# A change to a kernel

A Trainium2 kernel in raw Bass. Each change is traced through the code before it is run; then its result is given, and at the end why.

## The inputs

The reference program's inputs, by name, type and shape:

~~~text
x: float32 [3125, 256]
src: int32 [100000]
dst: int32 [100000]
edge_attr_3: float32 [100000, 3]
edge_attr_4: float32 [100000, 4]
edge_attr_8: float32 [100000, 8]
edge_weight: float32 [100000]
L0_gnn_W6: float32 [256, 256]
L0_gnn_b6: float32 [256]
L0_gnn_W7: float32 [256, 256]
L0_gnn_b7: float32 [256]
L0_gnn_Wp: float32 [256, 256]
L0_gnn_bp: float32 [256]
L1_gnn_w1_s: float32 [64, 64]
L1_gnn_w1_v: float32 [64, 64]
L1_gnn_wsc_s: float32 [64, 64]
L1_gnn_wsc_v: float32 [64, 64]
L1_gnn_w2_s: float32 [128, 64]
L1_gnn_w2_v: float32 [128, 64]
L1_gnn_fc_w1: float32 [8, 64]
L1_gnn_fc_w2: float32 [64, 64]
L1_gnn_fc_w3: float32 [64, 256]
L1_gnn_g_s: float32 [64]
L1_gnn_g_v: float32 [64]
L2_gnn_W: float32 [256, 256]
L2_gnn_a_src: float32 [8, 32]
L2_gnn_a_dst: float32 [8, 32]
L2_gnn_edge_W: float32 [256, 3]
L2_gnn_edge_b: float32 [256]
L2_gnn_bias: float32 [256]
L3_gnn_W: float32 [256, 256]
L3_gnn_b: float32 [256]
~~~

## The kernel

This version passes the check below. Parts that the changes do not touch are left out, as marked.

~~~python
from contextlib import ExitStack
import numpy as np
import concourse.bass as bass
from concourse import mybir
F32, I32, BF16 = mybir.dt.float32, mybir.dt.int32, mybir.dt.bfloat16
ALU, ACT, AX = mybir.AluOpType, mybir.ActivationFunctionType, mybir.AxisListType
def up(n, m):
    return -(-n // m) * m
P = 128
N, E, D = 3125, 100000, 256
NB = -(-N // P)
NPAD = NB * P
LAST = N - (NB - 1) * P
BJ = 16
EJ = up(-(-E // P), BJ)
EF = E - (P - 1) * EJ
PADS = EJ - EF
H, HD = 8, 32
MUL = 64
NCD = up((E + (P - 1) * NB) // P, 8)
GS = 2
NUS = up((E + (GS * P - 1) * NB) // (GS * P), 16)
NCS = NUS * GS
RD, RS = 8, 16
# ... lines 25 to 27 left out
TW = D + H
# ... lines 29 to 34 left out
    def n(self, k):
        return self.base + k
# ... lines 37 to 41 left out
    def s(self, c, ring):
        return self.sems[c % ring]
    def n(self, c, ring):
        return self.base[c % ring] + 16 * (c // ring + 1)
# ... lines 46 to 56 left out
def program(nc, t, out):
    with ExitStack() as ctx:
        v, a, pe, g, sp = nc.vector, nc.scalar, nc.tensor, nc.gpsimd, nc.sync
# ... lines 60 to 70 left out
        def dram(name, shape, dt=F32):
# ... lines 72 to 74 left out
        ps = [ctx.enter_context(nc.psum_tensor(f"bank{i}", [P, 512], F32))[:, :] for i in range(8)]
        rec_d_dram, rec_s_dram = dram("rec_d", (P * NCD + PADS, RD)), dram("rec_s", (P * NCS + PADS, RS))
# ... lines 77 to 82 left out
        din_dram = dram("din_dram", (NB, P))
# ... lines 84 to 87 left out
        ident, iota = sb("ident", P), sb("iota", P)
        lane = sb("lane", 1)
        rec_d = sb("rec_d_sb", NCD * RD)
        big = sb("big", NCS * RS)
        acc = sb("acc", 2 * NCD * H)
# ... lines 93 to 95 left out
        deg_d, deg_s = sb("deg_d", 2 * NB), sb("deg_s", 2 * NB)
# ... lines 97 to 104 left out
        def cut(buf, at, n, *dims):
            r = buf[:, at:at + n]
            if len(dims) == 2:
                r = r.rearrange("p (a b) -> p a b", a=dims[0])
            if len(dims) == 3:
                r = r.rearrange("p (a b c) -> p a b c", a=dims[0], b=dims[1])
            return r
# ... lines 112 to 119 left out
        def by_rank(table):
            rows_in = table.shape[0] - PADS
            return table[0:rows_in].rearrange("(p c) r -> p (c r)", p=P)
        v_step, a_step = signal("vector_step"), signal("scalar_step")
        def then_v(ins):
            ins.then_inc(v_step.s, 1)
            v_step.over(1)
            v.wait_ge(v_step.s, v_step.n(0))
        def drained(ins):
            v.drain()
# ... lines 130 to 134 left out
        def meet():
            for eng in (v, a, pe, g):
                eng.drain().then_inc(met.s, 1)
# ... lines 138 to 159 left out
        scattered_s, scattered_d, deg_kept = signal("scattered_s"), signal("scattered_d"), signal("degrees_kept")
# ... lines 161 to 203 left out
        earlier = ring[:, o:o + 4 * BJ]
# ... lines 205 to 225 left out
        ones, before = small[:, 0:P], small[:, P:2 * P]
# ... lines 227 to 239 left out
        DIN = 9600
        def prepare_pool():
# ... lines 242 to 248 left out
            g.memset(pad_s.rearrange("p (c r) -> p c r", r=RS)[:, :, S_SL], -1.0).then_inc(made.s, 1)
# ... lines 250 to 276 left out
        def load_lanes(buf, name, j0, nj, landed):
            for p0, part in lane_rows(name, j0, nj):
                sp.dma_start(buf[p0:p0 + part.shape[0], 0:part.shape[1]], part).then_inc(landed.s, 16)
        def prepare_sync():
# ... lines 281 to 287 left out
            sp.dma_start(rec_s_dram[0:P * NCS].rearrange("(p n c) r -> p n (c r)", p=P, n=RS),
                         rows(pad_s, RS, NCS)).then_inc(prefilled.s, 16)
# ... lines 290 to 298 left out
            sp.dma_start(key_dram[6 * P:EJ], turned_key[0:EJ - 6 * P, 6 * P:7 * P]).then_inc(key_out.s, 16)
            sp.wait_ge(key_out.s, 32)
            for b in range(NBATCH):
                if b >= 2:
                    sp.wait_ge(bcast_used.s, bcast_used.n(b - 1))
                sp.dma_start(bcast[b % 2].rearrange("p j e -> p (j e)"),
                             key_dram[b * BJ:(b + 1) * BJ].rearrange("(o j) p -> o (j p)", o=1)
                             .to_broadcast([P, BJ * P])).then_inc(bcast_in.s(b, 2), 16)
# ... lines 307 to 312 left out
        def prepare_scalar():
# ... lines 314 to 316 left out
            for part in range(QUARTERS):
                js = slice(part * EH, (part + 1) * EH)
                landed += 16 * 3 * (3 if part * EH < EF else 2)
                a.wait_ge(attrs_in.s, landed)
                a.copy(stage_s[:, js, S_SH:S_SH + 4], ea4_raw).then_inc(attrs_staged.s, 1)
                a.copy(stage_s[:, js, S_EA:S_EA + 8], ea8_raw).then_inc(attrs_staged.s, 1)
                a.copy(stage_d[:, js, D_EA:D_EA + 3], ea3_raw).then_inc(attrs_staged.s, 1)
                a.copy(stage_d[:, js, D_W], w_raw[:, js]).then_inc(attrs_staged.s, 1)
            for b in range(NBATCH):
                a.wait_ge(step_done.s, step_done.n(b + 1))
                a.copy(snap[b % 2].rearrange("p j k -> p (j k)"), ps[2 + b % 2][:, 0:(BJ + 1) * NB]
                       ).then_inc(prefix_kept.s, 1)
                for half in range(2):
                    ins = a.copy(lane_hot[b % 2][half].rearrange("p j e -> p (j e)"), hot_bank[half])
# ... lines 331 to 356 left out
        def rank_tensor(b):
# ... lines 358 to 363 left out
            pe.matmul(bank[:, 0:nk * NB].rearrange("p (j k) -> p j k", j=nk), ident, rows(carry, nk, NB),
# ... lines 365 to 371 left out
            for half in range(2):
                for q in range(HT):
                    ins = pe.transpose(hot_bank[half][:, q * P:(q + 1) * P], hot_lo[b % 2][:, half * HT + q, :],
# ... lines 375 to 384 left out
        def prepare_tensor():
# ... lines 386 to 388 left out
            for q in range(7):
                width = min(P, EJ - q * P)
                ins = pe.transpose(key_bank[q // 4][0:width, (q % 4) * P:(q % 4 + 1) * P],
                                   key_f[:, q * P:q * P + width], ident)
# ... lines 393 to 422 left out
        def block_starts_vector():
# ... lines 424 to 426 left out
            drained(v.tensor_scalar(base, firsts, float(GS * P), None, ALU.mult))
        def block_places_vector(b):
            js = slice(b * BJ, (b + 1) * BJ)
# ... lines 430 to 436 left out
            table_rows(0, js, b, NCS)
        def count_vector(k, b):
            js, hi = slice(b * BJ, (b + 1) * BJ), hot_hi[2 + k]
            v.tensor_tensor(cnt_lo[b % 2][k], rows(iota_p, BJ, P), lanes(key_lo[k][:, js], BJ, P), ALU.is_equal)
            drained(v.tensor_tensor(hi, rows(iota_p[:, 0:NB], BJ, NB), lanes(key_hi[k][:, js], BJ, NB), ALU.is_equal))
            v.tensor_tensor(cnt_w[b % 2][k], hi.rearrange("p j (o k) -> p j o k", o=1).to_broadcast([P, BJ, 4, NB]),
                            w_part[:, :, js].rearrange("p s (j o) -> p j s o", o=1).to_broadcast([P, BJ, 4, NB]),
# ... lines 444 to 448 left out
        def unit_starts(unit, counted_edges, ends):
            drained(v.tensor_scalar(units_i, counted_edges, float(unit - 1), None, ALU.add))
            drained(v.tensor_scalar(units_i, units_i, unit.bit_length() - 1, None, ALU.logical_shift_right))
            drained(v.tensor_copy(units, units_i))
            drained(v.tensor_tensor_scan(ends, units, zeros.to_broadcast([P, NB]), 0.0, ALU.add, ALU.add))
            drained(v.tensor_tensor(firsts, ends, units, ALU.subtract))
        def start_vector():
            drained(v.tensor_copy(nodes, deg_d_first[:, NB:2 * NB]))
            v.drain().then_inc(totals.s, 1)
            v.wait_ge(offsets_in.s, 1)
            unit_starts(P, ps[0][:, 5 * NB:6 * NB], ends_d)
            drained(v.tensor_scalar(start, firsts, float(P), None, ALU.mult))
            v.tensor_tensor(start, start, ps[0][:, 4 * NB:5 * NB], ALU.add).then_inc(start_ready.s, 1)
        def rank_vector(b):
            js = slice(b * BJ, (b + 1) * BJ)
# ... lines 464 to 475 left out
        def rows_vector(b):
            v.drain()
# ... lines 478 to 482 left out
            table_rows(1, slice(b * BJ, (b + 1) * BJ), b, NCD)
        def table_rows(k, js, b, chunks):
# ... lines 485 to 490 left out
            if padded < BJ:
                n = BJ - padded
                drained(v.tensor_scalar(place[:, 0:n], iota[:, 0:n], float(P * chunks + b * BJ + padded - EF), pad_lane,
                                       ALU.add, ALU.mult))
                drained(v.tensor_tensor(place_hi[:, padded:BJ], place_hi[:, padded:BJ], place[:, 0:n], ALU.add))
            v.scalar_tensor_tensor(out=row_of[k][:, js], in0=place_lo, scalar=float(chunks), in1=place_hi,
                                   op0=ALU.mult, op1=ALU.add).then_inc(rows_ready.s, 1)
        def bucket_numbers(nb, j, number, ends, out_i):
# ... lines 499 to 501 left out
            return v.tensor_scalar(out_i[:, 0:j], bucket_of[:, 0:j], float(nb - 1), None, ALU.min)
        def count_fields_vector():
# ... lines 504 to 517 left out
            v.drain().then_inc(fields_staged.s, 1)
        def prepare_vector():
            for buf in (src_i, dst_i):
                v.memset(buf[:, EF:EJ], 4095)
            v.memset(w_raw[:, EF:EJ], 0.0)
            v.drain().then_inc(consts.s, 1)
# ... lines 524 to 529 left out
            v.tensor_scalar(ident, iota, lane[:, 0:1], None, ALU.is_equal)
            v.tensor_scalar(before, iota, lane[:, 0:1], None, ALU.is_gt)
            v.tensor_scalar(at_or_behind, iota, lane[:, 0:1], -1.0, ALU.is_le, ALU.mult)
            v.tensor_scalar(pad_lane, lane, float(P - 1), None, ALU.is_equal)
# ... lines 534 to 536 left out
            v.drain().then_inc(consts.s, 1)
# ... lines 538 to 543 left out
            v.drain().then_inc(consts.s, 1)
# ... lines 545 to 548 left out
            v.drain().then_inc(fields_staged.s, 1)
            block_starts_vector()
            v.wait_ge(key_turned.s, 1)
            for q in range(7):
                width = min(P, EJ - q * P)
# ... lines 554 to 567 left out
                        count_vector(k, b - 2)
            v.wait_ge(counted_used.s, 2)
            degrees_vector(0, deg_s)
            degrees_vector(1, deg_d_first)
            start_vector()
            for b in range(NBATCH + 3):
                if b < NBATCH:
                    rank_vector(b)
                if b >= 3:
                    rows_vector(b - 3)
            v.wait_ge(number_made.s, 2)
            bucket_numbers(NB, JS, number_s, ends_s, bucket_i).then_inc(numbers_ready.s, 1)
            v.drain()
            bucket_numbers(NB, JD, number_d, ends_d, block_i).then_inc(numbers_ready.s, 1)
# ... lines 582 to 588 stand in the diff
        o += 2 * P
        h1 = cut(acc, o, 2 * 512, 2, 512)
# ... lines 591 to 605 stand in the diff
        rec_turned, rec_kept = signal("rec_turned"), signal("rec_kept")
        first_done, first_act = signal("first_done"), signal("first_act")
        second_done, second_act = signal("second_done"), signal("second_act")
        third_done, w_kept = signal("third_done"), signal("w_kept")
# ... lines 610 to 626 stand in the diff
                             t["L1_gnn_fc_w1"]).then_inc(fc_in.s, 16)
            for k in range(2):
                sp.dma_start(fc2[k * MUL:(k + 1) * MUL, k * MUL:(k + 1) * MUL],
                             t["L1_gnn_fc_w2"]).then_inc(fc_in.s, 16)
# ... lines 631 to 636 stand in the diff
                        sp.wait_ge(rec_turned.s, n - 2)
                        sp.wait_ge(w_kept.s, 8 * (n - 2))
                    sp.dma_start(rec_b[:, n % 3, :], by_rank(rec_s_dram)[:, n * P:(n + 1) * P]
                                 ).then_inc(rec_b_in.s(n, 3), 16)
                i = n - 2
                if i >= 0:
# ... lines 643 to 711 stand in the diff
                    i = c // 8
# ... lines 713 to 719 stand in the diff
                    a.wait_ge(third_done.s, c + 1)
                    if k == 0:
# ... lines 722 to 741 stand in the diff
        table_out, col_turned, col_kept = signal("table_out"), signal("col_turned"), signal("col_kept")
        col_product, col_ended = signal("col_product"), signal("col_ended")
        var_ready, root_ready = signal("var_ready"), signal("root_ready")
        table_ready, weights_in = signal("table_ready"), signal("weights_in")
        stats = ring[:, 5000:5000 + NB * 6].rearrange("p (b s) -> p b s", s=6)
        mv = ring[:, 5200:5200 + NB * 2].rearrange("p (b s) -> p b s", s=2)
        rstd = ring[:, 5300:5300 + NB]
        def root_scalar(buf):
            a.wait_ge(var_ready.s, var_ready.n(1))
            a.activation(buf, buf, ACT.Sqrt).then_inc(root_ready.s, 1)
            var_ready.over(1)
        def reciprocal_of_root(buf):
            v.wait_ge(root_ready.s, root_ready.n(1))
# ... lines 755 to 769 left out
        def write_table(table, view):
            sp.wait_ge(table_ready.s, table_ready.n(1))
            sp.dma_start(table.rearrange("(b p) k -> p b k", p=P), view).then_inc(table_out.s, 16)
            table_ready.over(1)
            table_out.over(16)
# ... lines 775 to 778 left out
        def linear_tensor(view, weight, width=D):
            for n in range(NB + 2):
                if n < NB:
                    if n >= 4:
                        pe.wait_ge(col_kept.s, col_kept.n(n - 3))
                    for k in range(2):
                        ins = pe.transpose(ps[n % 4][:, k * P:(k + 1) * P], view[:, n, k * P:(k + 1) * P], ident)
# ... lines 786 to 795 left out
        def linear_keep(b):
# ... lines 797 to 799 left out
            a.copy(turned[:, b % 4, :], ps[b % 4][:, 0:D]).then_inc(col_kept.s, 1)
# ... lines 801 to 813 left out
        x_zeroed, x_in, rec_in = signal("x_zeroed"), signal("x_in"), signal("rec_in")
        hot_made, din_picked, normed = signal("hot_made"), signal("din_picked"), signal("normed")
        norm_squared, norm_rooted = signal("norm_squared"), signal("norm_rooted")
        weighed, summed, added = signal("weighed"), signal("summed"), signal("added")
# ... lines 818 to 821 left out
        staged = cut(big, 0, NB * TW, NB, TW)
        acc0 = cut(acc, 0, NB * D, NB, D)
        xg = cut(big, NB * TW, RG * TW, RG, TW)
        onehot = cut(acc, NB * D, 16 * P, 16, P)
# ... lines 826 to 829 left out
        row_parts = [acc[:, NB * D + k * 3 * NT * P // 2:NB * D + (k + 1) * 3 * NT * P // 2].bitcast(BF16)
# ... lines 831 to 837 left out
        def rows_tensor():
            pe.wait_ge(rec_in.s, 16)
            for f, where in enumerate(row_fields):
                for g_i in range(NT):
                    c0 = last_chunk(g_i)
                    ins = pe.transpose(ps[2 * f + g_i // 4][:, g_i % 4 * P:(g_i % 4 + 1) * P],
                                       recd3[:, c0:c0 + P, where], ident)
                ins.then_inc(rows_turned.s, 1)
        def rows_vector_parts():
            for f in range(4):
# ... lines 848 to 862 left out
                v.drain().then_inc(rows_split.s, 1)
# ... lines 864 to 874 left out
        def first_sync():
# ... lines 876 to 881 left out
            sp.dma_start(rec_d, by_rank(rec_d_dram)).then_inc(rec_in.s, 16)
# ... lines 883 to 888 left out
        def first_pool():
            g.wait_ge(table_out.s, table_out.n(0))
            g.wait_ge(rec_in.s, 16)
            for c in range(NCD):
                if c >= RG and c % 2 == 0:
                    g.wait_ge(summed.s, summed.n((c - RG) // 2 + 1))
# ... lines 895 to 898 left out
        def first_vector():
# ... lines 900 to 905 left out
            v.wait_ge(rec_in.s, 16)
            rows_vector_parts()
            v.wait_ge(din_in.s, 16)
            blk1, blk2 = Numbers(v, regs_v, blk_d_row, NB - 1), Numbers(v, regs_v2, blk_d_row, NB - 1)
            for n in range(NCD + 24):
# ... lines 911 to 918 left out
                if 0 <= c < NCD:
# ... lines 920 to 924 left out
                    ins = v.tensor_tensor(picked[:, c % 8, :], dst_hot[i % 4][:, c % 8, :],
                                          acc[:, bass.ds(blk2.at(c) * P + DIN, P)], ALU.mult)
# ... lines 927 to 944 left out
                if c >= 0:
                    if c % 2 == 0:
                        v.wait_ge(summed.s, summed.n(c // 2 + 1))
                    if c >= 1:
                        v.wait_ge(added.s, added.n(c))
                    here = acc[:, bass.ds(blk1.at(c) * D, D)]
                    v.tensor_tensor(here, here, half_bank(c), ALU.add).then_inc(added.s, 1)
        def first_scalar():
            for n in range(NCD + 12):
# ... lines 954 to 960 left out
                if c >= 0:
# ... lines 962 to 965 left out
                    if c >= 16 and c % 2 == 0:
                        a.wait_ge(summed.s, summed.n(c // 2 - 7))
                    ins = a.mul(onehot[:, c % 16, :], dst_hot[c // 8 % 4][:, c % 8, :], norm[:, c:c + 1])
                    if c % 2 == 1:
                        ins.then_inc(weighed.s, 1)
        def half_bank(c):
            return ps[c // 2 % 8][:, c % 2 * D:c % 2 * D + D]
        def first_tensor():
            rows_tensor()
            pe.wait_ge(rows_split.s, 4)
            for c in range(NCD):
                pe.wait_ge(gathered.s(c, RG), gathered.n(c, RG))
                if c % 2 == 0:
                    pe.wait_ge(weighed.s, weighed.n(c // 2 + 1))
                    if c >= 16:
                        pe.wait_ge(added.s, added.n(c - 14))
                pe.matmul(half_bank(c), onehot[:, c % 16, :], xg[:, c % RG, 0:D], start=True, stop=True)
                if c % 2 == 1:
                    pe.drain().then_inc(summed.s, 1)
        first_sync()
        first_pool()
        first_vector()
        first_scalar()
        first_tensor()
        gathered.over(NCD, RG)
        weighed.over(NCD // 2)
# ... lines 992 to 1006 stand in the diff
        hg = cut(ring, 0, R2 * D, R2, D)
        hot20 = cut(acc, NB * D, 20 * P, 20, P)
        def gather_pool(slot, table, index, count, ring_len):
            g.wait_ge(table_out.s, table_out.n(0))
            for c in range(count):
                if c >= ring_len and c % 2 == 0:
                    g.wait_ge(summed.s, summed.n((c - ring_len) // 2 + 1))
                g.indirect_dma_start(
                    out=slot[:, c % ring_len, :], out_offset=None, in_=table,
                    in_offset=bass.IndirectOffsetOnAxis(ap=index(c), axis=0)).then_inc(gathered.s(c, ring_len), 16)
# ... lines 1017 to 1023 stand in the diff
                    ins = v.tensor_scalar(hot20[:, n % 20, :], iota, recd3[:, n, D_DL:D_DL + 1], norm[:, n:n + 1],
# ... lines 1025 to 1059 stand in the diff
            load(wsc[:, MUL:2 * MUL], t["L1_gnn_wsc_v"])
            load(w2[:, 0:MUL], t["L1_gnn_w2_s"])
# ... lines 1062 to 1071 stand in the diff
        added.over(NCD // 2)
        meet()
        h7 = acc0
        linear_tensor(acc0, w7)
        linear_scalar()
        then_v(relu_bias_vector(h7, b7))
        linear_over()
        meet()
        def residual_vector():
            for b in range(NB):
                v.wait_ge(col_product.s, col_product.n(b + 1))
                v.tensor_tensor(x3[:, b, :], x3[:, b, :], ps[4 + b % 4][:, 0:D], ALU.add).then_inc(col_ended.s, 1)
                v.wait_ge(col_ended.s, col_ended.n(b + 1))
                ins = v.tensor_tensor(x3[:, b, :], x3[:, b, :], bp, ALU.add)
# ... lines 1086 to 1093 left out
        acc1 = cut(acc, 0, NB * 512, NB, 512)
        turned1 = cut(ring, 0, 1024, 2, 512)
        neg_sl = norm[:, 0:NCS]
        keys_kept = signal("keys_kept")
        def vector_parts(bank, b):
            for q in range(4):
                part = x3[:, b, 0:MUL] if q == 0 else x3[:, b, MUL + q - 1:4 * MUL:3]
                ins = pe.transpose(bank[0:MUL, q * P:(q + 1) * P], part, ident)
# ... lines 1102 to 1123 left out
        def y_scalar():
            for b in range(NB):
# ... lines 1126 to 1128 left out
                a.copy(turned1[0:MUL, b % 2, :], ps[b % 2][0:MUL, :]).then_inc(col_kept.s, 1)
        def y_vector():
            v.wait_ge(rec_in.s, 32)
# ... lines 1132 to 1141 left out
            v.drain().then_inc(table_ready.s, 1)
# ... lines 1143 to 1148 left out
        v.wait_ge(table_out.s, table_out.n(0))
# ... lines 1150 to 1160 left out
        assert o <= ring.shape[1]
# ... lines 1162 to 1169 left out
        wq_in = again(fc_in, 16 * 18)
        def third_sync():
# ... lines 1172 to 1178 left out
            for c in range(NCS):
# ... lines 1180 to 1187 left out
        def third_pool():
            for n in range(NCS + 6):
                if n < NCS:
# ... lines 1191 to 1200 left out
        def third_scalar():
            a.wait_ge(keys_kept.s, 1)
            for n in range(NCS + 7):
                c = n - 7
                if c >= 0:
# ... lines 1206 to 1209 left out
                    for d in range(3):
                        ins = a.mul(dots[:, c % 2, d * MUL:(d + 1) * MUL], vectors[:, d * MUL:(d + 1) * MUL],
# ... lines 1212 to 1214 left out
                if 0 <= c < NCS:
                    i, hot = c // 4, oh1[c // 4 % 2]
                    if c % 4 == 0 and i >= 2:
                        a.wait_ge(summed.s, summed.n(4 * i - 4))
                    ins = a.activation(hot[:, c % 4, :], iota, ACT.Abs, bias=neg_sl[:, c:c + 1])
                    if c % 4 == 3:
                        then_a(ins)
                        a.activation(hot, hot, ACT.Relu, bias=1.0, scale=-1.0).then_inc(hot_made.s, 1)
        def third_vector():
            then_v(v.memset(acc, 0.0))
            blk = Numbers(v, regs_v, blk_s_row, NB - 1)
            for n in range(NCS + 3):
                c = n
                if c < NCS:
# ... lines 1229 to 1234 left out
                    if c >= 2:
                        v.wait_ge(summed.s, summed.n(c - 1))
# ... lines 1237 to 1245 left out
                if c >= 0 and c % GS == GS - 1:
                    u = c // GS
                    v.wait_ge(summed.s, summed.n(c + 1))
                    if u >= 1:
                        v.wait_ge(added.s, added.n(u))
                    here = acc[:, bass.ds(blk.at(u) * 512, 512)]
                    v.tensor_tensor(here, here, ps[6 + u % 2], ALU.add).then_inc(added.s, 1)
        def third_tensor():
            for c in range(NCS):
# ... lines 1255 to 1261 left out
                if c % GS == 0 and u >= 2:
                    pe.wait_ge(added.s, added.n(u - 1))
                pe.matmul(ps[6 + u % 2], oh1[c // 4 % 2][:, c % 4, :], mid[:, c % 2, 0:512],
                          start=(c % GS == 0), stop=(c % GS == GS - 1)).then_inc(summed.s, 1)
# ... lines 1266 to 1271 left out
        gathered.over(NCS, RY)
        w_rows_in.over(NCS, W1)
        summed.over(NCS)
        added.over(NUS)
        hot_made.over(NCS // 4)
        meet()
        o1 = cut(big, 0, NB * D, NB, D)
# ... lines 1279 to 1282 left out
        def output_tensor():
            for n in range(NB + 1):
                if n < NB:
                    if n >= 2:
                        pe.wait_ge(col_kept.s, col_kept.n(n - 1))
                    for q in range(4):
                        at1 = 3 * P if q == 0 else (q - 1) * P
                        pe.transpose(ps[4 * (n % 2)][:, q * P:(q + 1) * P], acc1[:, n, at1:at1 + P], ident)
# ... lines 1291 to 1300 left out
        def output_scalar():
            root_scalar(dn)
            for n in range(NB + 2):
                if n < NB:
# ... lines 1305 to 1307 left out
                    a.copy(turned_a[:, n % 2, :], ps[4 * (n % 2)])
                    a.copy(turned_x[0:MUL, n % 2, :], ps[4 * (n % 2) + 1][0:MUL, :]).then_inc(col_kept.s, 1)
# ... lines 1310 to 1320 left out
        def output_vector():
            v.tensor_scalar(dn, deg_s[:, NB:2 * NB], 1.0, None, ALU.max).then_inc(var_ready.s, 1)
            reciprocal_of_root(dn)
            then_v(v.tensor_scalar(dn, dn, float(1.0 / np.sqrt(2.0 * MUL)), None, ALU.mult))
# ... lines 1325 to 1353 left out
        alpha, amax = cut(acc, 0, NCD * H, NCD, H), cut(acc, NCD * H, NCD * H, NCD, H)
        source = cut(acc, 0, NB * TW, NB, TW)
        big_b = big.bitcast(BF16)
# ... lines 1357 to 1360 left out
        hmask, cmask, h_of = big[:, o:o + H], big[:, o + H:o + H + 16], big[:, o + 24:o + 24 + P]
        o += 24 + P
        amat = cut(big, o + 4, 32, 2, 16)
        first_lane, last_lane, ones_row = (big[:, o + 36 + k:o + 37 + k] for k in range(3))
        assert o + 39 <= big.shape[1]
        wexp = wts[:, 1280:1280 + P].bitcast(BF16)
        step = wts[:, 1408:1408 + P]
# ... lines 1368 to 1412 left out
        def attention_scalar():
            for n in range(NB + 3):
# ... lines 1415 to 1417 left out
                if b >= 0:
                    a.wait_ge(col_product.s, col_product.n(b + 1))
                    a.copy(source[:, b, :], ps[4 + b % 4][:, 0:TW])
                    a.copy(heads[:, b, 0, :], ps[4 + b % 4][:, H:LW2]).then_inc(source_kept.s, 1)
            a.drain().then_inc(table_ready.s, 1)
            a.wait_ge(ends_spread.s, ends_spread.n(1))
            for k, buf in enumerate((first_bc, last_bc)):
                for half in range(2):
                    a.copy(buf[:, half * CH:(half + 1) * CH], ps[2 * k + half][:, 0:CH]).then_inc(ends_kept.s, 1)
        def attention_vector():
# ... lines 1428 to 1433 left out
            v.drain().then_inc(ends_flags.s, 1)
# ... lines 1435 to 1441 left out
            v.drain().then_inc(amat_made.s, 1)
# ... lines 1443 to 1447 left out
            v.drain().then_inc(att_kept.s, 1)
# ... lines 1449 to 1468 left out
        def attention_constants_vector():
# ... lines 1470 to 1472 left out
            v.drain()
            for edges in ea_t:
                ins = v.tensor_scalar(edges, edges, ones_row, None, ALU.add)
            v.drain().then_inc(edges_cleared.s, 1)
# ... lines 1477 to 1495 left out
            v.drain().then_inc(consts_made.s, 1)
# ... lines 1497 to 1507 left out
        both = cut(ring, o, 2 * P, 2, P)
# ... lines 1509 to 1533 left out
        v.wait_ge(table_out.s, table_out.n(0))
# ... lines 1535 to 1566 left out
        def logits_tensor():
            blk = Numbers(pe, regs_t, blk_d_row, NB - 1)
            pe.wait_ge(consts_made.s, consts_made.n(1))
            for n in range(NCD + 24):
# ... lines 1571 to 1596 left out
                for i in range(NBT):
                    end = min(16 * i + 15, NCD - 1)
                    parts = in_batch(i) * H
                    if n == end + 4:
# ... lines 1601 to 1603 left out
                        pe.transpose(ps[5][0:parts, 0:P], alpha[:, 16 * i:16 * i + parts // H, :]
                                     .rearrange("p c h -> p (c h)"), ident).then_inc(logits_turned.s, 1)
# ... lines 1606 to 1613 left out
        def logits_scalar():
            a.wait_ge(consts_made.s, consts_made.n(1))
            for n in range(NCD + 16):
# ... lines 1617 to 1622 left out
                for i in range(NBT):
# ... lines 1624 to 1631 left out
                    if n == min(16 * i + 6, NCD + 1):
# ... lines 1633 to 1635 left out
                        a.copy(turns[0:parts, i % 2, 0:P], ps[6][0:parts, 0:P]).then_inc(turns_kept.s, 1)
# ... lines 1637 to 1649 left out
        def logits_vector():
# ... lines 1651 to 1657 left out
            for n in range(NCD + 16):
# ... lines 1659 to 1671 left out
                if 0 <= c < NCD:
                    v.drain()
                    v.tensor_reduce(reds[:, c % 32, :], prod3[:, c % 3, :].rearrange("p (h d) -> p h d", h=H), AX.X,
                                    ALU.add)
                for i in range(NBT):
                    end = min(16 * i + 15, NCD - 1)
                    parts = in_batch(i) * H
                    if n == end + 2:
                        here = alpha[:, 16 * i:end + 1, :]
                        r0 = 16 * (i % 2)
                        v.drain()
# ... lines 1683 to 1685 left out
                    if n == end + 8:
                        v.wait_ge(logits_turned.s, logits_turned.n(i + 1))
                        v.wait_ge(turns_kept.s, turns_kept.n(i + 1))
                        if i >= 1:
                            v.drain()
                        v.tensor_tensor_scan(forth[0:parts, :], turns[0:parts, i % 2, 0:P], ps[5][0:parts, 0:P], -BIG,
                                             ALU.add, ALU.max).then_inc(maxed.s, 1)
                        v.drain()
# ... lines 1694 to 1732 left out
        def weighted_rows(eng, c):
            eng.wait_ge(exps.s, exps.n(c // 4 + 1))
            eng.wait_ge(spill.s(c, RB), spill.n(c, RB))
            if c >= 8:
                eng.wait_ge(summed.s, summed.n(c - 7))
# ... lines 1738 to 1743 left out
        def sums_scalar():
            a.copy(ident_b3, ident)
            a.copy(away_b[:, 0, :], off_first).then_inc(aways_made.s, 1)
            for n in range(NCD + 6):
                if n < NCD and n % 4 == 0:
                    i, hot = n // 4, oh3[n // 4 % OH3]
                    if i >= OH3:
                        a.wait_ge(summed.s, summed.n(4 * (i - OH3) + 4))
# ... lines 1752 to 1754 left out
                    a.activation(hot, hot, ACT.Relu, bias=1.0, scale=-1.0).then_inc(hot_made.s, 1)
                c = n - 6
                if c >= 0 and c % 4 == 3:
                    i = c // 4
                    a.wait_ge(lowered.s, lowered.n(1 if 4 * i + 4 <= CH else 2))
                    if i >= 2:
                        a.wait_ge(summed.s, summed.n(4 * i - 4))
# ... lines 1762 to 1766 left out
        def sums_tensor():
# ... lines 1768 to 1771 left out
            for k in range(4 * H):
                half, h, reach = k // (2 * H), k // 2 % H, (fwd, bwd)[k % 2]
# ... lines 1774 to 1776 left out
                pe.matmul(ps[k % 8][:, 0:CH], lanes(ident[0:H, h:h + 1], 1, P)[:, 0, :],
                          reach[:, half * CH:(half + 1) * CH], start=False, stop=True).then_inc(carry_spread.s, 1)
            pe.wait_ge(carry_used.s, carry_used.n(4 * H))
            pe.wait_ge(accs_zeroed.s, accs_zeroed.n(1))
            for c in range(NCD):
                pe.wait_ge(hot_made.s, hot_made.n(c // 4 + 1))
                pe.wait_ge(msgs_v.s, msgs_v.n(c + 1))
                if c >= 8:
                    pe.wait_ge(added.s, added.n(c - 7))
                pe.matmul(ps[c % 8][:, 0:TW], oh3[c // 4 % OH3][:, c % 4, :], msg[:, c % 8, :],
                          start=True, stop=True).then_inc(summed.s, 1)
        def carry_vector():
# ... lines 1789 to 1794 left out
            v.drain().then_inc(carried.s, 1)
            k = 0
            for half in range(2):
                cs = slice(half * CH, (half + 1) * CH)
                for h in range(H):
                    for _ in range(2):
# ... lines 1801 to 1803 left out
                        v.drain()
                        k += 1
                v.tensor_tensor(alpha[:, cs, :], alpha[:, cs, :], amax[:, cs, :], ALU.subtract).then_inc(lowered.s, 1)
        def sums_vector():
            blk = Numbers(v, regs_v, blk_d_row, NB - 1)
            v.wait_ge(accs_zeroed.s, accs_zeroed.n(1))
            for n in range(NCD + 4):
# ... lines 1811 to 1814 left out
                if c >= 0:
                    v.wait_ge(summed.s, summed.n(c + 1))
                    if c >= 1:
                        v.wait_ge(added.s, added.n(c))
                    here = big[:, bass.ds(blk.at(c) * TW, TW)]
                    v.tensor_tensor(here, here, ps[c % 8][:, 0:TW], ALU.add).then_inc(added.s, 1)
            v.wait_ge(added.s, added.n(NCD))
# ... lines 1822 to 1853 left out
        def scaled_vector():
            v.tensor_scalar(dinv, deg_d[:, NB:2 * NB], 1.0, None, ALU.add).then_inc(var_ready.s, 1)
# ... lines 1856 to 1864 left out
        def fourth_vector():
            blk = Numbers(v, regs_v, blk_s_row, NB - 1)
            for n in range(NCS + 16):
                if n < NCS:
                    if n >= 20 and n % 2 == 0:
                        v.wait_ge(summed.s, summed.n(n // 2 - 9))
# ... lines 1871 to 1874 left out
                if u >= 0 and n % 2 == 1:
                    v.wait_ge(summed.s, summed.n(u + 1))
                    if u >= 1:
                        v.drain()
                    here = acc[:, bass.ds(blk.at(u) * D, D)]
                    v.tensor_tensor(here, here, ps[u % 8][:, 0:D], ALU.add).then_inc(added.s, 1)
        def fourth_tensor():
            for c in range(NCS):
                u = c // 2
                pe.wait_ge(gathered.s(c, R4), gathered.n(c, R4))
                if c % 2 == 0:
                    pe.wait_ge(hot_made.s, hot_made.n(u + 1))
                    if u >= 8:
                        pe.wait_ge(added.s, added.n(u - 7))
                pe.matmul(ps[u % 8][:, 0:D], oh20[:, c % 20, :], sg[:, c % R4, :],
                          start=(c % 2 == 0), stop=(c % 2 == 1))
                if c % 2 == 1:
                    pe.drain().then_inc(summed.s, 1)
        def end_vector():
            v.wait_ge(added.s, added.n(NUS))
# ... lines 1895 to 1900 left out
            v.drain().then_inc(table_ready.s, 1)
# ... lines 1902 to 1917 left out
        v.wait_ge(table_out.s, table_out.n(0))
# ... lines 1919 to 1947 left out
~~~

## The check

Each version is built for the chip and then run in the instruction-level simulator with its race detector on. The run must end, and the outputs must be finite and agree with the reference within bounds. A version can fail by a data race, a semaphore race, a deadlock, NaN or inf, wrong values, a read of memory that it has not written, or a refusal by the build. The simulator fills memory that was never written with NaN and refuses most reads of bytes that still belong to an earlier tile. The race detector takes semaphore waits and drains, with what follows from them, as order. Queue order serves between TensorE's matmuls and transposes, except in the row-tile case below; on another engine it does not order a compute instruction's write after an earlier compute instruction's read, whatever the distance. It also counts as data races, when nothing orders them, two engines on one PSUM bank and 32-partition quadrant, reads included; two matmuls from different row tiles of one tiling mode into one bank and quadrant; and two Pool instructions in which different Q7 cores both read or both write the same 16 partitions, the cores being counted from each operand's start partition. A wait on an engine's compute instruction covers its earlier compute instructions. Most reads of SBUF or PSUM bytes last written under another tensor's name are refused, padding included.

## Change 1, to the kernel above

~~~diff
--- before.py
+++ after.py
@@ -582,7 +582,9 @@
             v.drain()
             v.tensor_copy(deg_d, deg_d_first)
             v.drain().then_inc(deg_kept.s, 1)
-        o = 0
+        RW = 16
+        w_out = cut(big, 0, RW * D, RW, D)
+        o = NB * D + 20 * P
         rec_b = cut(acc, o, 3 * P, 3, P)
         o += 3 * P
         rec_t = cut(acc, o, 2 * P, 2, P)
@@ -591,15 +593,14 @@
         o += 2 * 512
         h2 = cut(acc, o, 2 * 512, 2, 512)
         o += 2 * 512
-        RW = 16
-        w_out = cut(acc, o, RW * D, RW, D)
-        o += RW * D
         fc1 = cut(acc, o, 512, 4, P)
         o += 512
         fc2, fc3 = acc[:, o:o + P], acc[:, o + P:o + P + D]
         o += P + D
-        assert o <= DIN
+        assert o <= acc.shape[1]
         fc_all = acc[:, o - 512 - P - D:o]
+        turned_bank, first_bank, second_bank = ps[4][:, 0:P], ps[4], ps[5]
+        third_bank = [ps[6 + c % 2][:, c // 2 * D:c // 2 * D + D] for c in range(4)]
         din_t, din_row = ring[0:NB, 5200:5200 + P], acc[:, DIN:DIN + NPAD]
         fc_zeroed, fc_in, fc_scaled = signal("fc_zeroed"), signal("fc_in"), signal("fc_scaled")
         rec_b_in, w_stored = slots("rec_b_in", 3), slots("w_stored", 2)
@@ -610,17 +611,20 @@
         din_turned, din_ready = signal("din_turned"), signal("din_ready")
         din_out, din_in = signal("din_out"), signal("din_in")
         NG = NCS // 8
-        def mlp_vector():
-            v.wait_ge(scattered_s.s, 16 * EJ)
-            v.memset(fc_all, 0.0).then_inc(fc_zeroed.s, 1)
-            v.wait_ge(fc_in.s, 16 * 18)
-            then_v(v.tensor_scalar(fc3, fc3, 0.125, None, ALU.mult))
-            v.tensor_scalar(fc3[:, 2 * MUL:3 * MUL], fc3[:, 2 * MUL:3 * MUL], 0.5773502691896258, None,
-                            ALU.mult).then_inc(fc_scaled.s, 1)
+        def din_vector():
             v.wait_ge(din_turned.s, 1)
             v.tensor_copy(din_t, ps[4][0:NB, 0:P]).then_inc(din_ready.s, 1)
-        def mlp_sync():
+        def din_sync():
             sp.wait_ge(scattered_s.s, 16 * EJ)
+            sp.wait_ge(din_ready.s, 1)
+            sp.dma_start(din_dram, din_t).then_inc(din_out.s, 16)
+            sp.wait_ge(din_out.s, 16)
+            sp.dma_start(din_row, din_dram.rearrange("(o b) p -> o (b p)", o=1).to_broadcast([P, NPAD])
+                         ).then_inc(din_in.s, 16)
+        def din_tensor():
+            pe.wait_ge(deg_kept.s, 1)
+            pe.transpose(ps[4][0:NB, 0:P], deg_d[:, 0:NB], ident).then_inc(din_turned.s, 1)
+        def mlp_weights_sync():
             sp.wait_ge(fc_zeroed.s, 1)
             for k in range(8):
                 sp.dma_start(fc1[k * RS + S_EA:k * RS + S_EA + 8, k // 2, (k % 2) * MUL:(k % 2) * MUL + MUL],
@@ -631,6 +635,12 @@
                 for to, part in enumerate((2, 0, 3, 1)):
                     sp.dma_start(fc3[k * MUL:(k + 1) * MUL, to * MUL:(to + 1) * MUL],
                                  t["L1_gnn_fc_w3"][:, part * MUL:(part + 1) * MUL]).then_inc(fc_in.s, 16)
+        def mlp_weights_vector():
+            v.wait_ge(fc_in.s, 16 * 18)
+            then_v(v.tensor_scalar(fc3, fc3, 0.125, None, ALU.mult))
+            v.tensor_scalar(fc3[:, 2 * MUL:3 * MUL], fc3[:, 2 * MUL:3 * MUL], 0.5773502691896258, None,
+                            ALU.mult).then_inc(fc_scaled.s, 1)
+        def mlp_sync():
             for n in range(NG + 2):
                 if n < NG:
                     if n >= 3:
@@ -643,69 +653,56 @@
                     sp.wait_ge(w_kept.s, 8 * (i + 1))
                     sp.dma_start(weights_dram[8 * i:8 * i + 8].rearrange("c p k -> p c k"),
                                  w_out[:, 8 * (i % 2):8 * (i % 2) + 8, :]).then_inc(w_stored.s(i, 2), 16)
-            sp.wait_ge(din_ready.s, 1)
-            sp.dma_start(din_dram, din_t).then_inc(din_out.s, 16)
-            sp.wait_ge(din_out.s, 16)
-            sp.dma_start(din_row, din_dram.rearrange("(o b) p -> o (b p)", o=1).to_broadcast([P, NPAD])
-                         ).then_inc(din_in.s, 16)
-        def mlp_tensor():
-            pe.wait_ge(deg_kept.s, 1)
-            pe.wait_ge(fc_scaled.s, 1)
-            for n in range(8 * NG + 14):
-                i = n // 8
-                c = n - 5
-                if c >= 0 and c % 8 == 0 and c // 8 < NG:
-                    i = c // 8
-                    pe.wait_ge(rec_b_in.s(i, 3), rec_b_in.n(i, 3))
-                    if i >= 1:
-                        pe.wait_ge(rec_kept.s, i)
-                    pe.transpose(ps[0][:, 0:P], rec_b[:, i % 3, :], ident).then_inc(rec_turned.s, 1)
-                c = n - 7
-                if c >= 0 and c % 8 == 0 and c // 8 < NG:
-                    i = c // 8
-                    pe.wait_ge(rec_kept.s, i + 1)
-                    if i >= 1:
-                        pe.wait_ge(first_act.s, i)
-                    for j in range(4):
-                        ins = pe.matmul(ps[1][:, j * P:(j + 1) * P], fc1[:, j, :], rec_t[:, i % 2, :],
-                                        start=True, stop=True)
-                    ins.then_inc(first_done.s, 1)
-                c = n - 10
-                if c >= 0 and c % 8 == 0 and c // 8 < NG:
-                    i = c // 8
-                    pe.wait_ge(first_act.s, i + 1)
-                    if i >= 1:
-                        pe.wait_ge(second_act.s, i)
-                    pe.matmul(ps[4], fc2, h1[:, i % 2, :], start=True, stop=True).then_inc(second_done.s, 1)
-                c = n - 14
-                if 0 <= c < NCS:
-                    i, k = c // 8, c % 8
-                    half = slice((k % 2) * MUL, (k % 2) * MUL + MUL)
-                    if k == 0:
-                        pe.wait_ge(second_act.s, i + 1)
-                    if c >= 3:
-                        pe.wait_ge(w_kept.s, c - 2)
-                    pe.matmul(ps[5 + c % 3][:, 0:D], h2[half, i % 2, (k // 2) * P:(k // 2) * P + P],
-                              fc3[half, :], start=True, stop=True).then_inc(third_done.s, 1)
-            pe.wait_ge(deg_kept.s, 1)
-            pe.wait_ge(second_act.s, NG)
-            pe.transpose(ps[4][0:NB, 0:P], deg_d[:, 0:NB], ident).then_inc(din_turned.s, 1)
+        MLP_STEPS = 8 * NG + 14
+        def mlp_tensor_step(n):
+            c = n - 5
+            if c >= 0 and c % 8 == 0 and c // 8 < NG:
+                i = c // 8
+                pe.wait_ge(rec_b_in.s(i, 3), rec_b_in.n(i, 3))
+                if i >= 1:
+                    pe.wait_ge(first_act.s, i)
+                pe.transpose(turned_bank, rec_b[:, i % 3, :], ident).then_inc(rec_turned.s, 1)
+            c = n - 7
+            if c >= 0 and c % 8 == 0 and c // 8 < NG:
+                i = c // 8
+                pe.wait_ge(rec_kept.s, i + 1)
+                for j in range(4):
+                    ins = pe.matmul(first_bank[:, j * P:(j + 1) * P], fc1[:, j, :], rec_t[:, i % 2, :],
+                                    start=True, stop=True)
+                ins.then_inc(first_done.s, 1)
+            c = n - 10
+            if c >= 0 and c % 8 == 0 and c // 8 < NG:
+                i = c // 8
+                pe.wait_ge(first_act.s, i + 1)
+                if i >= 1:
+                    pe.wait_ge(second_act.s, i)
+                pe.matmul(second_bank, fc2, h1[:, i % 2, :], start=True, stop=True).then_inc(second_done.s, 1)
+            c = n - 14
+            if 0 <= c < NCS:
+                i, k = c // 8, c % 8
+                half = slice((k % 2) * MUL, (k % 2) * MUL + MUL)
+                if k == 0:
+                    pe.wait_ge(second_act.s, i + 1)
+                if c >= 4:
+                    pe.wait_ge(w_kept.s, c - 3)
+                pe.matmul(third_bank[c % 4], h2[half, i % 2, (k // 2) * P:(k // 2) * P + P],
+                          fc3[half, :], start=True, stop=True).then_inc(third_done.s, 1)
         def mlp_scalar():
-            for n in range(8 * NG + 14):
+            for n in range(MLP_STEPS):
                 c = n - 5
                 if c >= 0 and c % 8 == 0 and c // 8 < NG:
                     i = c // 8
                     a.wait_ge(rec_turned.s, i + 1)
                     if i >= 2:
                         a.wait_ge(first_done.s, i - 1)
-                    a.copy(rec_t[:, i % 2, :], ps[0][:, 0:P]).then_inc(rec_kept.s, 1)
+                    a.copy(rec_t[:, i % 2, :], turned_bank).then_inc(rec_kept.s, 1)
                 c = n - 7
                 if c >= 0 and c % 8 == 0 and c // 8 < NG:
                     i = c // 8
                     a.wait_ge(first_done.s, i + 1)
                     if i >= 2:
                         a.wait_ge(second_done.s, i - 1)
-                    a.activation(h1[:, i % 2, :], ps[1], ACT.Silu, scale=float(1.0 / np.sqrt(8.0))
+                    a.activation(h1[:, i % 2, :], first_bank, ACT.Silu, scale=float(1.0 / np.sqrt(8.0))
                                  ).then_inc(first_act.s, 1)
                 c = n - 10
                 if c >= 0 and c % 8 == 0 and c // 8 < NG:
@@ -713,7 +710,7 @@
                     a.wait_ge(second_done.s, i + 1)
                     if i >= 2:
                         a.wait_ge(third_done.s, 8 * (i - 1))
-                    a.activation(h2[:, i % 2, :], ps[4], ACT.Silu, scale=0.125).then_inc(second_act.s, 1)
+                    a.activation(h2[:, i % 2, :], second_bank, ACT.Silu, scale=0.125).then_inc(second_act.s, 1)
                 c = n - 14
                 if 0 <= c < NCS:
                     i, k = c // 8, c % 8
@@ -722,20 +719,18 @@
                         a.wait_ge(rec_b_in.s(i, 3), rec_b_in.n(i, 3))
                         if i >= 2:
                             a.wait_ge(w_stored.s(i, 2), w_stored.n(i, 2) - 16)
-                    a.mul(w_out[:, c % RW, 0:2 * MUL], ps[5 + c % 3][:, 0:2 * MUL],
+                    a.mul(w_out[:, c % RW, 0:2 * MUL], third_bank[c % 4][:, 0:2 * MUL],
                           rec_b[:, i % 3, k * RS + S_SH:k * RS + S_SH + 1])
-                    a.copy(w_out[:, c % RW, 2 * MUL:D], ps[5 + c % 3][:, 2 * MUL:D]).then_inc(w_kept.s, 1)
+                    a.copy(w_out[:, c % RW, 2 * MUL:D], third_bank[c % 4][:, 2 * MUL:D]).then_inc(w_kept.s, 1)
         prepare_pool()
         prepare_sync()
         prepare_scalar()
         prepare_tensor()
         prepare_vector()
-        mlp_vector()
-        mlp_sync()
-        mlp_tensor()
-        mlp_scalar()
-        v.wait_ge(w_stored.s(NG - 2, 2), w_stored.n(NG - 2, 2))
-        v.wait_ge(w_stored.s(NG - 1, 2), w_stored.n(NG - 1, 2))
+        din_vector()
+        din_sync()
+        din_tensor()
+        v.wait_ge(scattered_s.s, 16 * EJ)
         v.wait_ge(scattered_d.s, 16 * EJ)
         v.wait_ge(numbers_in.s, 32)
         meet()
@@ -992,15 +987,18 @@
         summed.over(NCD // 2)
         added.over(NCD)
         meet()
-        h6 = cut(big, 0, NB * D, NB, D)
+        h6 = cut(big, RW * D, NB * D, NB, D)
         def h6_vector():
             v.wait_ge(weights_in.s, weights_in.n(0))
             relu_bias_vector(h6, b6).then_inc(table_ready.s, 1)
         pe.wait_ge(weights_in.s, weights_in.n(0))
         linear_tensor(acc0, w6)
         linear_scalar()
+        v.memset(fc_all, 0.0).then_inc(fc_zeroed.s, 1)
+        mlp_weights_sync()
         h6_vector()
         linear_over()
+        mlp_weights_vector()
         write_table(h6_table, h6)
         meet()
         R2 = 22
@@ -1017,7 +1015,7 @@
         def second_vector():
             then_v(v.memset(acc0, 0.0))
             blk = Numbers(v, regs_v, blk_d_row, NB - 1)
-            for n in range(NCD + 16):
+            for n in range(NCD + 8):
                 if n < NCD:
                     if n >= 20 and n % 2 == 0:
                         v.wait_ge(summed.s, summed.n(n // 2 - 9))
@@ -1025,35 +1023,40 @@
                                           ALU.is_equal, ALU.mult)
                     if n % 2 == 1:
                         ins.then_inc(weighed.s, 1)
-                c = n - 16
+                c = n - 8
                 if c >= 0:
                     if c % 2 == 0:
                         v.wait_ge(summed.s, summed.n(c // 2 + 1))
                     if c >= 1:
                         v.drain()
                     here = acc[:, bass.ds(blk.at(c) * D, D)]
-                    ins = v.tensor_tensor(here, here, half_bank(c), ALU.add)
+                    ins = v.tensor_tensor(here, here, quarter_bank(c), ALU.add)
                     if c % 2 == 1:
                         ins.then_inc(added.s, 1)
+        def quarter_bank(c):
+            return ps[c // 2 % 4][:, c % 2 * D:c % 2 * D + D]
         def second_tensor():
+            pe.wait_ge(fc_scaled.s, 1)
+            step = 0
             for c in range(NCD):
+                while step * NCD < (c + 1) * MLP_STEPS:
+                    mlp_tensor_step(step)
+                    step += 1
                 p = c // 2
                 pe.wait_ge(gathered.s(c, R2), gathered.n(c, R2))
                 if c % 2 == 0:
                     pe.wait_ge(weighed.s, weighed.n(p + 1))
-                    if p >= 8:
-                        pe.wait_ge(added.s, added.n(p - 7))
-                pe.matmul(half_bank(c), hot20[:, c % 20, :], hg[:, c % R2, :], start=True, stop=True)
+                    if p >= 4:
+                        pe.wait_ge(added.s, added.n(p - 3))
+                ins = pe.matmul(quarter_bank(c), hot20[:, c % 20, :], hg[:, c % R2, :], start=True, stop=True)
                 if c % 2 == 1:
-                    pe.drain().then_inc(summed.s, 1)
+                    ins.then_inc(summed.s, 1)
         recs3 = cut(big, 0, NCS * RS, NCS, RS)
         w1 = wts[0:MUL, 0:2 * MUL]
         wsc = wts[0:MUL, 128:128 + 2 * MUL]
         w2 = wts[:, 256:256 + 2 * MUL]
         gain_s, gain_v = wts[:, 384:384 + MUL], wts[:, 448:448 + MUL]
         def second_sync():
-            sp.wait_ge(table_out.s, table_out.n(0))
-            sp.dma_start(big[:, 0:NCS * RS], by_rank(rec_s_dram)).then_inc(rec_in.s, 16)
             load(w1[:, 0:MUL], t["L1_gnn_w1_s"])
             load(w1[:, MUL:2 * MUL], t["L1_gnn_w1_v"])
             load(wsc[:, 0:MUL], t["L1_gnn_wsc_s"])
@@ -1062,10 +1065,16 @@
             load(w2[:, MUL:2 * MUL], t["L1_gnn_w2_v"])
             load(gain_s, everywhere("L1_gnn_g_s", MUL))
             load(gain_v, everywhere("L1_gnn_g_v", MUL))
+            mlp_sync()
+            sp.wait_ge(table_out.s, table_out.n(0))
+            sp.wait_ge(w_stored.s(NG - 2, 2), w_stored.n(NG - 2, 2))
+            sp.wait_ge(w_stored.s(NG - 1, 2), w_stored.n(NG - 1, 2))
+            sp.dma_start(big[:, 0:NCS * RS], by_rank(rec_s_dram)).then_inc(rec_in.s, 16)
         second_sync()
         gather_pool(hg, h6_table, lambda c: recd3i[:, c, D_IDX:D_IDX + 1], NCD, R2)
         second_vector()
         second_tensor()
+        mlp_scalar()
         gathered.over(NCD, R2)
         weighed.over(NCD // 2)
         summed.over(NCD // 2)
~~~

### Trace

1. The diff, hunk by hunk.
- Hunk 1: `w_out` moves from `acc` to `big[:, 0:4096]`; `o` starts at `NB * D + 20 * P`; `rec_b`, `rec_t`, `h1`, `h2`, `fc1..3` shift up in `acc`; the assert becomes `o <= acc.shape[1]`.
- New names: `turned_bank` and `first_bank` in `ps[4]`, `second_bank` is `ps[5]`, `third_bank` is four half-banks of `ps[6]`, `ps[7]`.
- Hunk 2: the din work is split into `din_vector`, `din_sync`, `din_tensor`; the fc loads and scaling become `mlp_weights_sync`, `mlp_weights_vector`.
- Hunk 3: `mlp_tensor` becomes `mlp_tensor_step(n)`; the transpose waits on `first_act` instead of `rec_kept`; the first matmuls lose their `first_act` wait; the third matmul waits `w_kept >= c - 3`.
- Hunk 4: `mlp_scalar` reads the new banks; the prepare phase drops the MLP and the `w_stored` waits.
- Hunk 5: `h6` moves to `big` offset `RW * D`; the `fc_all` memset and weight loads join the h6 phase.
- Hunk 6: the second phase uses `quarter_bank` (`ps[0..3]`), lag 8, interleaves the MLP steps, and increments `summed` from the matmul instead of a drain.
- Hunk 7: `second_sync` runs `mlp_sync`, then reloads `big`; `mlp_scalar()` joins the phase.

2. Constants. NB = 25. EJ = up(782, 16) = 784. NCD = up(103175 // 128 = 806, 8) = 808. NUS = up(106375 // 256 = 415, 16) = 416, NCS = 832, NG = 104, MLP_STEPS = 846. `acc` has 2·808·8 = 12928 columns, `big` 832·16 = 13312.

3. Layout in `acc`. `o` = 6400 + 2560 = 8960. `rec_b` 8960..9344, `rec_t` ..9600, `h1` ..10624, `h2` ..11648, `fc1` ..12160, `fc2` ..12288, `fc3` ..12544. The assert 12544 <= 12928 holds. `hot20` ends at 8960, so it meets `rec_b` without overlap. Does `fc_all` (11648..12544) overwrite `din_row` (9600..12800) while it is needed? `first_vector` reads `din_row`; the memset is issued after the `meet()` that ends the first phase, which drains VectorE. That closes it. In `big`, `h6` spans 4096..10496, clear of `w_out` 0..4096 and inside 13312.

4. The din path. `din_tensor` writes `ps[4]` after `pe.wait_ge(deg_kept.s, 1)`. `deg_kept` is raised by a VectorE drain after `bucket_numbers`, which follows `v.wait_ge(number_made.s, 2)`. Which banks `key_bank` and `hot_bank` use is left out, so an earlier ScalarE read of `ps[4]` cannot be traced. `din_vector` waits `din_turned`; `din_sync` waits `scattered_s` and `din_ready` before the store and `din_out` before the reload. That printed chain is ordered.

5. Weights. The memset raises `fc_zeroed`, `mlp_weights_sync` waits for it, and issues 8 + 2 + 2·4 = 18 DMAs, matching `16 * 18`. `mlp_weights_vector` scales `fc3`, with `then_v` between the two overlapping operations; `second_tensor` begins with `pe.wait_ge(fc_scaled.s, 1)`. No cycle: SP waits only on an instruction that VectorE issues before its `fc_in` wait.

6. `ps[4]` shared by transpose and first matmul. Batch i: transpose at n = 8i + 5, ScalarE copies `turned_bank` after `rec_turned >= i + 1`; the matmuls at n = 8i + 7 wait `rec_kept >= i + 1`, so the copy is complete before the bank is overwritten. The Silu reads the bank after `first_done`; the next transpose waits `first_act >= i`, the Silu of batch i − 1. The dropped `first_act` wait on the matmuls is thus already passed on the same queue. Both directions are closed. `ps[5]` keeps its `second_act` and `second_done` pair.

7. `third_bank`. For c = 0..3: `ps[6][:, 0:256]`, `ps[7][:, 0:256]`, `ps[6][:, 256:512]`, `ps[7][:, 256:512]`. Chunks c and c − 2 therefore share a bank in different columns, on all 128 partitions. The write is `pe.matmul(third_bank[c % 4], ...)` behind `if c >= 4: pe.wait_ge(w_kept.s, c - 3)`. The reads are `a.mul` and `a.copy` after `third_done >= c + 1`, and `w_kept` reaches c + 1 when chunk c has been read. Is the read of chunk c − 2 ordered before the write of chunk c?
- c = 0 (n = 14): PE waits `second_act >= 1`, writes `ps[6]` low half. ScalarE then reads it in its step 14.
- c = 1 (n = 15): `ps[7]`, no `w_kept` wait.
- c = 2 (n = 16): writes `ps[6]` high half; k = 2 and c < 4, so there is no wait at all in the step. ScalarE's read of `ps[6]` for chunk 0 is unordered against it.
- c = 400: wait `w_kept >= 397` covers chunks up to 396; chunk 398, same bank `ps[6]`, is uncovered by that wait.
- c = 831: `w_kept >= 828` covers 827; chunk 829 in `ps[7]` is uncovered.

The old code used three whole banks with `w_kept >= c - 2`, which covered chunk c − 3, the previous user of the bank.

8. Does another wait close c = 2? Between steps 14 and 16 PE also runs the aggregation waits. The loop `step * 808 < (c + 1) * 846` gives steps 0, 1 at c = 0 and roughly one per chunk after: step 14 at c = 13 (11312 < 11844), step 15 at c = 14, step 16 at c = 15. The waits there are `gathered` (Pool DMAs, for these chunks behind `table_out`), `weighed` and `added` (VectorE, which waits only on its own `vector_step` and on `summed`, raised by PE). None descends from a ScalarE instruction of step 14. The latest ScalarE wait PE has passed is `second_act >= 1`, from ScalarE step 10. The Trainium skill, page "PSUM — Partial Sum Buffer", states that two engines on one bank and quadrant collide even at disjoint columns, and that guarding must go by bank rather than address. The check counts this as a data race. The finding: TensorE write of chunk 2 against ScalarE read of chunk 0 in `ps[6]`.

9. Row tiles. `half` alternates partitions 0..63 and 64..127 by k parity, and the bank alternates by c parity, so `ps[6]` always takes row tile 0 and `ps[7]` row tile 64. No cross-tile pair lands in one bank.

10. `quarter_bank`. Pair p uses bank p % 4. VectorE reads chunks 2p, 2p + 1 after `summed >= p + 1`, raised by the odd matmul. The Trainium skill, page "TensorE: Matmul & The Clock Gate", states that matmuls complete in program order, so that increment covers the even one. PE reuses the bank at p + 4 after `added >= p + 1`, raised by the odd add of pair p. Deadlock? Pair p needs `weighed >= p + 1` (VectorE n = 2p + 1) and `added >= p − 3` (chunk 2p − 7, also n = 2p + 1), which needs `summed >= p − 3`, already produced. Progress holds.

11. SP order. `mlp_sync` waits only on `rec_turned` and `w_kept`, produced in this phase. The reload of `big[:, 0:13312]` waits `table_out` (h6 stored) and both last `w_stored` slots, which cover all `w_out` writes and reads. Pool's gathers wait on `table_out`, raised by a DMA issued before the phase, so SP's long loop blocks nothing.

12. Weighing. Space, operands and counts hold, and no wait cycle shows. The bank conflict in `ps[6]` at MLP chunk 2 is an unordered pair on every schedule and recurs on later chunks. The din transpose comes earlier but rests on unprinted lines and would be the same kind of fault. The forecast is a data race reported on `third_bank` early in the second phase.

Verdict before the run: it fails with a data race (chance of passing: 4 in 100).

### Result

The version failed with a data race.

~~~text
PsumBankConflict: PSUM bank conflict (core 0): PE WRITE(bank6) and the earlier Activation READ(bank6) both use PSUM bank 6, partitions 0-31, and nothing orders them: the earlier instruction is Activation instruction #1103 and engine PE is only synchronized with Activation instructions through #1101.
Prior Instruction I-60135 : ACT TensorCopy out=[dt.float32@big_set+128:[[13312, 128], [1, 128]]] in=[dt.float32@bank6_set+128:[[512, 128], [1, 128]]]  update:S[w_kept]++1
Current Instruction I-54860 :  PE Matmult out=[dt.float32@bank6_set+256:[[512, 128], [1, 256]]] in=[dt.float32@acc_set+12288:[[12928, 64], [1, 256]], dt.float32@acc_set+10752:[[12928, 64], [1, 128]]] start_tensor_calc=True stop_tensor_calc=True tile_size=(64, 128) tile_position=(0, 0)  update:S[third_done]++1
~~~

## Trying a fix

Steps 7 and 8 found this. The write at `bank6` column 256 is chunk 2's matmul into `third_bank[2]`; Activation #1103 is chunk 0's copy from column 128, with PE synchronized only through #1101. A repair must order `w_kept >= c - 1` before every chunk from 2.

~~~diff
--- before.py
+++ after.py
@@ -684,6 +684,6 @@
                 if k == 0:
                     pe.wait_ge(second_act.s, i + 1)
-                if c >= 4:
-                    pe.wait_ge(w_kept.s, c - 3)
+                if c >= 2:
+                    pe.wait_ge(w_kept.s, c - 1)
                 pe.matmul(third_bank[c % 4], h2[half, i % 2, (k // 2) * P:(k // 2) * P + P],
                           fc3[half, :], start=True, stop=True).then_inc(third_done.s, 1)
~~~

Chunk c - 2 is the last earlier user of the bank, and `w_kept >= c - 1` means both its reads are finished. Chunk c - 1 uses the other bank. The new risk is a wait cycle, but ScalarE's copy of chunk c - 2 needs only TensorE work issued two steps earlier, plus loads and stores of older batches. The half-banks, layout and other waits stay. A fault further on, hidden by the early stop, remains possible. Chance of passing: 87 in 100.

The patched version passed the check.

The run confirms that `w_kept >= c - 1` orders every chunk's write after the last reads of its bank and brings no deadlock. The patch cures the fault; the patched version was not run on a chip. Two sentences written before the run need limits. The wait `w_kept >= c - 1` is one way to make the order, not the only one: any wait that puts the last reads of the bank before the write would serve. The loads that ScalarE needs for chunk c − 2 include that chunk's own batch, through `rec_b_in`, and not only older ones; TensorE has already waited for that load before the batch's transpose, so this adds no cycle. It gives up the overlap of chunk c's matmul with the reads of chunk c − 2. Mending `third_bank` as two whole-bank slots indexed by `c % 2` would need the same wait, so the half-banks add no depth.

## Why change 1 failed

The deciding rule comes from the check and the Trainium skill, page "PSUM — Partial Sum Buffer": two engines on one bank and quadrant must be ordered, even at disjoint columns.

The original kernel gave each slot a whole bank. Its `w_kept >= c - 2` covered chunk c − 3, the bank's previous user.

By that page, overlapping accesses on trn2 raise `PSUM_COLLISION` and can corrupt reads; a chip was not run.

The trace in hindsight. The forecast was right. Step 7 decided it, naming chunk 2's write against chunk 0's read in `ps[6]`.

Step 8 is false in one place: "The latest ScalarE wait PE has passed is `second_act >= 1`, from ScalarE step 10." At step 15, n − 7 = 8, so PE passes `pe.wait_ge(rec_kept.s, i + 1)` with value 2, raised in ScalarE step 13. That still precedes chunk 0's reads, so the finding holds.

Step 4 rested on left-out lines. The run reported nothing at the din transpose, and the patched version passed with those lines unchanged, which settles that doubt for the checker. Step 3 leaned on the partly printed `meet()`. The recurrence on later chunks in step 12 follows from the waits but was not shown separately, since the failing run stopped at its first report.

To carry over. When a ring of PSUM slots is repacked so that two slots share a bank, check that the waits passed before the matmul cover the other engine's last access to that bank and quadrant, not merely to its own columns. Include the first trips, where the slot's own wait is skipped.
